# A change to a kernel

A Trainium2 kernel in raw Bass. Each change is traced through the code before it is run; then its result is given, and at the end why.

## The inputs

From the reference program:

~~~python
kernel_name = 'mk_gnn_ffn_d2_gnn_r8_3aae04'
~~~

The reference program's inputs, by name, type and shape:

~~~text
x: float32 [2500, 256]
src: int32 [40000]
dst: int32 [40000]
edge_type_8: int32 [40000]
L0_gnn_W1: float32 [8, 256, 256]
L0_gnn_self_w1: float32 [256, 256]
L0_gnn_b1: float32 [256]
L0_gnn_W2: float32 [8, 256, 256]
L0_gnn_self_w2: float32 [256, 256]
L0_gnn_b2: float32 [256]
L0_ffn_Wg: float32 [8, 256]
L0_ffn_bg: float32 [8]
L0_ffn_W1: float32 [8, 1024, 256]
L0_ffn_b1: float32 [8, 1024]
L0_ffn_W2: float32 [8, 256, 1024]
L0_ffn_b2: float32 [8, 256]
L1_gnn_W1: float32 [256, 256]
L1_gnn_b1: float32 [256]
L1_gnn_W2: float32 [256, 256]
L1_gnn_b2: float32 [256]
L1_gnn_W3: float32 [256, 128]
L1_gnn_b3: float32 [128]
L1_gnn_Wp: float32 [128, 256]
L1_gnn_bp: float32 [256]
L1_ffn_Wr: float32 [256, 8]
L1_ffn_br: float32 [8]
L1_ffn_ln_g: float32 [8, 256]
L1_ffn_ln_b: float32 [8, 256]
L1_ffn_W1: float32 [8, 256, 1024]
L1_ffn_b1: float32 [8, 1024]
L1_ffn_W2: float32 [8, 1024, 256]
L1_ffn_b2: float32 [8, 256]
~~~

## The kernel

This version passes the check below. Parts that the changes do not touch are left out, as marked.

~~~python
from collections import namedtuple
from contextlib import ExitStack, contextmanager
import concourse.bass as bass
from concourse import mybir
F32 = mybir.dt.float32
U32 = mybir.dt.uint32
F16 = mybir.dt.float16
F32R = mybir.dt.float32r
I32 = mybir.dt.int32
ALU = mybir.AluOpType
ACT = mybir.ActivationFunctionType
AX = mybir.AxisListType
P = 128
NODES = 2500
D = 256
KD = D // P
# ... lines 17 to 20 left out
ETILES = -(-EDGES // P)
EFULL = EDGES // P
EREST = EDGES - EFULL * P
ECH = -(-ETILES // P)
ELASTCH = ETILES - (ECH - 1) * P
REL = 8
GROUP = 4
GROUPS = (ETILES + TILES - 1 + TILES * (GROUP - 1)) // GROUP
PLACES = GROUPS * GROUP
# ... lines 30 to 38 left out
NARROWS = NPAD // NARROW
PER = P // NARROW
WINDOW = 6
# ... lines 42 to 48 left out
NODEW = (0, KD * D, 2 * KD * D, 2 * KD * D + KD * D // 2, 2 * KD * D + KD * D // 2 + D)
ACCW = D + 1
E = 8
H = 1024
HC = H // P
HB = H // 512
TOPK = 2
MTILES = (NPAD * TOPK + E * (P - 1)) // P
SLOTS = MTILES * P
W1E = KD * H
UNITW = KD * H
W2E = HC * D
# ... lines 61 to 68 stand in the diff
NEG = -3.0e38
RELW = KD * (REL + 1) * D
# ... lines 71 to 77 stand in the diff
    return not (isinstance(i, int) and i == 0)
class Chain:
    def __init__(self, eng, sem, base=0):
        self.eng, self.sem, self.base, self.n = eng, sem, base, 0
    def __call__(self, ins):
        ins.then_inc(self.sem, 1)
        self.n += 1
        self.eng.wait_ge(self.sem, self.base + self.n)
class Count:
    def __init__(self, sem):
        self.sem, self.base = sem, 0
# ... lines 89 to 91 left out
class Program:
    def __init__(self, nc, a, out, ctx):
        self.nc, self.a, self.out = nc, a, out
        def sb(name, shape, dt=F32):
            return ctx.enter_context(nc.sbuf_tensor(name, shape, dt))
# ... lines 97 to 104 left out
        self.gidx = [sb("gidx_relation", [P, ETILES], U32), sb("gidx_node", [P, ETILES], U32)]
# ... lines 106 to 129 left out
        self.experts_loaded = ctx.enter_context(nc.semaphore("experts_loaded"))
        self.experts_late = ctx.enter_context(nc.semaphore("experts_late"))
        self.gathered = [Count(ctx.enter_context(nc.semaphore(f"gathered{s}"))) for s in range(RINGROWS)]
        self.regathered = [Count(ctx.enter_context(nc.semaphore(f"regathered{s}"))) for s in range(BACKROWS)]
        self.added = [Count(ctx.enter_context(nc.semaphore(f"added_to_rows{s}"))) for s in range(2)]
# ... lines 135 to 137 left out
        self.pace = lambda: None
        def dram(name, shape):
            return nc.dram_tensor(name, shape, F32, kind="Internal").ap()
        self.tab_rel = dram("tab_rel", [NPAD * REL, D])
        self.tab_node = dram("tab_node", [NPAD, D])
        self.tab_half = dram("tab_half", [NPAD, D // 2])
        self.xsum = dram("x_sum", [ROWS, D])
        self.tab_counts = nc.dram_tensor("tab_counts", [TILES, P, NPAD], F16, kind="Internal").ap()
        self.split_weights = dram("split_weights", [(UNITS + LATE) // 2, P, 2 * WE])
# ... lines 147 to 156 left out
    def scoped(self, ctx, name, cols):
        self.scopes += 1
        return ctx.enter_context(self.nc.sbuf_tensor(f"{name}_{self.scopes}", [P, cols], F32))
    @contextmanager
    def relational_memory(self):
        with ExitStack() as ctx:
            halves = self.scoped(ctx, "relation_halves", 2 * RELW + 4 * D)
# ... lines 164 to 184 left out
    def count_memory(self):
        with ExitStack() as ctx:
# ... lines 187 to 193 left out
            turned = f32r("turned", 4 * D)
# ... lines 195 to 214 left out
    def run(self):
        a = self.a
        with self.relational_memory(), self.working():
            self.constants()
            self.edge_layout(self.relational(a["L0_gnn_W1"], a["L0_gnn_self_w1"]))
            self.transform(self.prep_norm, self.relation_groups(), self.tab_rel, halves=True, split=0)
            self.aggregate(self.tab_rel, self.gidx[0], D,
                           self.both(self.relational(a["L0_gnn_W2"], a["L0_gnn_self_w2"], bias=a["L0_gnn_b1"]),
                                     self.gate_weights(a["L0_ffn_WgT"], a["L0_gnn_b2"], self.wsmall[:, 0:D])),
                           0, count=True)
            self.transform(self.prep_sum, self.relation_groups(), self.tab_rel, relu=True, halves=True, split=1, degrees=True,
# ... lines 226 to 232 stand in the diff
            self.statistics(second=True)
            self.transform(self.prep_norm, self.node_groups(0), self.tab_node, halves=True, keep=True)
            for layer in range(3):
                self.node_layer(layer)
        with self.ring_memory():
            with self.working():
# ... lines 239 to 247 stand in the diff
        with self.stage_block() as (block, sem):
            masked = sem("masked")
            @block.gpsimd
            def _(pool):
                nc.gpsimd.memset(self.x[:, (TILES - 1) * D:TILES * D], 0.0)
                nc.gpsimd.memset(self.acc[:, :].rearrange("p (t w) -> p t w", w=ACCW)[:, :, D:ACCW], 0.0)
                nc.gpsimd.iota(self.iota_e[:, :], [[0, TILES], [1, E]], base=-E, channel_multiplier=0,
# ... lines 255 to 265 left out
    def fetch_x(self, sp, loaded):
        x = self.a["x"]
        xv = self.x[:, 0:(TILES - 1) * D].rearrange("p (t d) -> p t d", d=D)
        sp.dma_start(xv, x[0:(TILES - 1) * P, :].rearrange("(t p) d -> p t d", p=P)).then_inc(loaded, 16)
        sp.dma_start(self.x[0:LAST, (TILES - 1) * D:TILES * D], x[(TILES - 1) * P:NODES, :]).then_inc(loaded, 16)
        return 2
    def store_x(self, to):
        def store(sp, stored):
            sp.dma_start(to[0:NPAD, :].rearrange("(t p) d -> p t d", p=P), self.x[:, :].rearrange("p (t d) -> p t d", d=D)).then_inc(stored, 16)
            sp.dma_start(to[NPAD:ROWS, :], self.x[:, 0:D]).then_inc(stored, 16)
            return 2
        return store
    def both(self, *fetches):
        return lambda sp, loaded: sum(f(sp, loaded) for f in fetches)
    def edge_layout(self, fetch):
        nc, a = self.nc, self.a
        W = ECH * P
        with ExitStack() as ctx:
            names = ("dst", "src", "edge_type_8")
            big = self.rest
            at = [big[:, k * W:(k + 1) * W].bitcast(I32) for k in range(5)]
            raw, whole, part = at[0:3], at[3], at[4]
            col = lambda k, n=W: big[:, k:k + n]
            dstf, srcf, bucketf, narrowf, g0, key, low = (col((5 + k) * W) for k in range(7))
# ... lines 290 to 292 left out
            narrows = [col(12 * W + (ECH + 6) * PLACES + 2 * ECH * TILES + k * NARROWS, NARROWS) for k in range(2 * ECH)]
# ... lines 294 to 296 left out
            first, n, groups, base4, end4, valid4, shift, weight, of_bucket = (sc[0:TILES, 6 * ECH + k:6 * ECH + k + 1] for k in range(9))
# ... lines 298 to 305 left out
            (fetched, variance, rooted, x_loaded, padded, loaded, link, numbered, compared, bounded, counted, based, spread_ready, spread,
             keys_ready, turned, chosen, placed, ranked, done) = sem(
# ... lines 308 to 318 left out
            def _(sp):
                sp.wait_ge(padded, 3)
                for r, name in zip(raw, names):
                    full = a[name][0:EFULL * P].rearrange("(t e) -> t e", e=P)
                    for c in range(ECH):
                        k = min(P, EFULL - c * P)
                        sp.dma_start(r[0:k, c * P:(c + 1) * P], full[c * P:c * P + k, :]).then_inc(loaded, 16)
                    k = EFULL - (ECH - 1) * P
                    sp.dma_start(r[k:k + 1, (ECH - 1) * P:(ECH - 1) * P + EREST],
                                 a[name][EFULL * P:EDGES].rearrange("(t e) -> t e", t=1)).then_inc(loaded, 16)
                self.fetch_x(sp, x_loaded)
                sp.wait_ge(fetched, 16 * fetch(sp, fetched))
            @block.vector
            def _(dve):
                step = Chain(dve, link)
                v = nc.vector
                dve.wait_ge(loaded, 16 * 3 * (ECH + 1))
# ... lines 336 to 366 left out
                v.tensor_copy(groups, groups_int).then_inc(counted, 1)
# ... lines 368 to 459 left out
    def small(self, to, of, rows=KD, bias=None, bias_to=None):
        def fetch(sp, loaded):
            sp.dma_start(to.rearrange("p (k o) -> p k o", k=rows), of.rearrange("(k p) o -> p k o", p=P)).then_inc(loaded, 16)
            if bias is not None:
                row = self.bias[:, 0:bias.shape[0]] if bias_to is None else bias_to
                sp.dma_start(row, self.spread(bias)).then_inc(loaded, 16)
            return 1 + (bias is not None)
        return fetch
    def relational(self, of, self_of, bias=None):
        to, own = self.raw[:, 0:KD * REL * D], self.raw[:, KD * REL * D:RELW]
        to, of = to.rearrange("p (k r o) -> p k r o", k=KD, r=REL), of.rearrange("r (k p) o -> p k r o", p=P)
        def fetch(sp, loaded):
            for k in range(KD):
                self.pace()
                sp.dma_start(to[:, k], of[:, k]).then_inc(loaded, 16)
            self.pace()
            return KD + self.small(own, self_of, bias=bias)(sp, loaded)
# ... lines 477 to 481 left out
    def statistics(self, residual=False, second=False, fetch=None):
        nc = self.nc
        x3 = self.x[:, :].rearrange("p (t d) -> p t d", d=D)
        with self.stage_block() as (block, sem):
            link, variance, rooted, first_in, fetched, node_high = sem("link", "variance", "rooted", "first_in", "fetched", "node_high")
# ... lines 487 to 489 left out
            def _(sp):
# ... lines 491 to 504 left out
                sp.wait_ge(fetched, 16 * (n + 1))
# ... lines 506 to 531 left out
            def _(act):
                if second:
                    act.wait_ge(first_in, 16)
                    nc.scalar.activation(self.node_split[0][:, 0:NODEW[1]], self.node_raw[:, 0:NODEW[1]], ACT.Copy).then_inc(node_high, 1)
                self.root(act, variance, rooted)
                if second:
                    act.wait_ge(fetched, 16 * 9)
                    nc.scalar.activation(self.node_split[0][:, NODEW[1]:], self.node_raw[:, NODEW[1]:], ACT.Copy).then_inc(node_high, 1)
# ... lines 540 to 557 left out
    def prep_norm(self, i, s):
# ... lines 559 to 561 left out
    def prep_scaled(self, layer):
        bias, width = self.node_bias(layer), self.node_width(layer)
        def prep(i, s):
# ... lines 565 to 579 left out
    def strip_of(self, eng, layer, b):
        n = layer * TILES + b
        eng.wait_ge(self.strip_in[n % STRIPS], 16 * (n // STRIPS + 1))
# ... lines 583 to 586 left out
    def relation_groups(self):
# ... lines 588 to 595 left out
        groups = [([weights((KD * REL + k) * D, D) for k in range(KD)], D, self_term)]
# ... lines 597 to 608 left out
    def gate_groups(self):
        def put(ps, i, s):
            return self.nc.scalar.activation(self.scratch[:, bass.ds(i * E, E)], ps, ACT.Copy)
        return [([self.wgate[:, k * E:(k + 1) * E] for k in range(KD)], E, put)]
    def transform(self, *what, **how):
        with self.stage_block() as (block, sem):
            program = self.transformation(sem, *what, **how)
            @block.vector
            def _(dve):
                program.vector(dve)
            @block.gpsimd
            def _(pool):
                program.gpsimd(pool)
            @block.tensor
            def _(pe):
                program.tensor(pe)
            @block.scalar
            def _(act):
                program.scalar(act)
# ... lines 628 to 645 stand in the diff
            unit_high, unit_low, part_high, part_low, link, degree, rooted = sem(
                "unit_high", "unit_low", "part_high", "part_low", "link", "degree", "rooted")
            raw, half = ([self.units[k][:, u * UNITW:(u + 1) * UNITW] for u in range(2)] for k in range(2))
        def part(of, g):
            if g == 0:
                return of[:, KD * REL * D:RELW]
            return of[:, 0:KD * REL * D].rearrange("p (k c) -> p k c", k=KD)[:, :, (g - 1) * 512:g * 512]
        def bank(g, i, n):
            return self.ps[2 + (g if ng > 1 else i % 2)][:, 0:n]
        def vector(dve):
            v = nc.vector
            def ready(i):
                if kept and i >= 2:
                    dve.wait_ge(rows_kept, i - 1)
                prep(i, i % 2).then_inc(rows_ready, 1)
            def take(i):
                dve.wait_ge(turned, i + 1)
                if i >= 2:
                    dve.wait_ge(bank_full[ng - 1], i - 1)
                p = psT[i % 2][:, 0:chunks * P]
                if halves:
                    high, low = (r[:, 0:chunks * P] for r in self.row_halves[i % 2])
                    if relu:
                        v.tensor_single_scalar(high, p, 0.0, ALU.max).then_inc(high_ready, 1)
                    else:
                        v.tensor_copy(high, p).then_inc(high_ready, 1)
                    dve.wait_ge(high_ready, i + 1)
                    if relu:
                        v.scalar_tensor_tensor(out=low, in0=p, scalar=0.0, in1=high, op0=ALU.max, op1=ALU.subtract).then_inc(hT_ready, 1)
                    else:
                        v.tensor_tensor(low, p, high, ALU.subtract).then_inc(hT_ready, 1)
                elif relu:
# ... lines 678 to 687 stand in the diff
                                ALU.subtract).then_inc(part_low, 1)
            ready(0)
            if staged:
                low_part(0)
            for i in range(TILES):
                if i + 1 < TILES:
                    ready(i + 1)
                take(i)
# ... lines 696 to 703 stand in the diff
                    v.tensor_tensor(raw[u % 2].bitcast(F32R), raw[u % 2], half[u % 2].bitcast(F32R), ALU.subtract).then_inc(unit_low, 1)
            if degrees:
                counts = self.acc[:, :].rearrange("p (t w) -> p t w", w=ACCW)[:, :, D:ACCW]
                self.inverse_root(dve, Chain(dve, link), self.dinv, counts, 1.0, degree, rooted)
        def gpsimd(pool):
            if x_bias is not None:
                for i in range(TILES):
                    pool.wait_ge(bank_full[0], i + 1)
                    nc.gpsimd.tensor_tensor(self.x_tile(i), self.x_tile(i), x_bias, ALU.add)
            if not keep:
                return
            for i in range(TILES):
                high, low = (self.node_tile(0, i)[:, k * width:(k + 1) * width] for k in range(2))
                pool.wait_ge(bank_free[0], i + 1)
                nc.gpsimd.tensor_tensor(low, self.acc_tile(i, width), high, ALU.subtract)
        def tensor(pe):
            def turn(i):
                pe.wait_ge(rows_ready, i + 1)
                for k in range(chunks):
                    last = nc.tensor.transpose(psT[i % 2][:, k * P:(k + 1) * P], self.hn[i % 2][:, k * P:(k + 1) * P], self.ident[:, :])
                last.then_inc(turned, 1)
            def multiply(i):
                pe.wait_ge(hT_ready, i + 1)
# ... lines 727 to 742 left out
        def scalar(act):
            def load_unit(u):
                act.dma_start(raw[u % 2], self.a["ffn_units"][split * per_split + u]).then_inc(unit_in[u % 2], 16)
            def store_unit(u):
                s, w = u % 2, split * per_split + u
                act.wait_ge(unit_low, u + 1)
                to = self.split_weights[w // 2].rearrange("p (h w c) -> p h w c", h=2, w=2)[:, :, w % 2, :]
                act.dma_start(to[:, 0, :], half[s]).then_inc(unit_stored[s], 16)
                act.dma_start(to[:, 1, :], raw[s]).then_inc(unit_stored[s], 16)
            def unit_step(i):
                u = i // 2
                if i % 2 == 1:
                    if 0 <= u - 1 < per_split:
                        store_unit(u - 1)
                    if u < per_split:
                        act.wait_ge(unit_in[u % 2], 16 * (u // 2 + 1))
                        nc.scalar.activation(half[u % 2].bitcast(F32R), raw[u % 2], ACT.Copy).then_inc(unit_high, 1)
                elif 2 <= u < per_split:
                    act.wait_ge(unit_stored[u % 2], 32 * (u // 2))
                    load_unit(u)
            if staged:
                for u in range(2):
# ... lines 765 to 772 stand in the diff
                    nc.scalar.activation(self.acc_tile(i), self.hn[i % 2][:, :], ACT.Copy).then_inc(rows_kept, 1)
                for g, (_, n, put) in enumerate(groups):
                    if staged and g == 1 and i >= 2:
                        act.wait_ge(stored[i % 2], i // 2 * 16)
                    act.wait_ge(bank_full[g], i + 1)
                    last = put(bank(g, i, n), i, i % 2)
# ... lines 779 to 786 stand in the diff
                for s in range(2):
                    act.wait_ge(unit_stored[s], 32 * (per_split // 2))
            if degrees:
                self.root(act, degree, rooted)
        def sync(sp):
            fetches = fetch(sp, fetched) if fetch is not None else 0
            if keep:
# ... lines 794 to 797 left out
            if fetches:
                sp.wait_ge(fetched, 16 * fetches)
            if table is None:
                return
            if kept:
                for s in range(2):
                    sp.wait_ge(rows_kept, TILES // 2 * (s + 1))
# ... lines 805 to 810 left out
            for i in range(TILES):
# ... lines 812 to 816 left out
                else:
                    sp.dma_start(table[i * P:(i + 1) * P, :], self.acc_tile(i, width)).then_inc(stored[i % 2], 16)
# ... lines 819 to 821 left out
    def aggregate(self, table, gidx, width, fetch, split, count=False):
# ... lines 823 to 825 left out
        with self.stage_block() as (block, sem):
            onehot_ready, landed, consumed, summed, added, ones_set, fetched, unit_high, unit_low = sem(
# ... lines 828 to 830 left out
            unit_in, unit_stored = sem("unit_in", "unit_stored")
            strip_stored = [sem(f"strip_stored{s}") for s in range(2)]
            raw, high = self.late_unit
# ... lines 834 to 840 left out
            narrows = NARROWS // 2
            per_split = LATE // 2
# ... lines 843 to 848 left out
            def _(sp):
                def land(t):
                    sp.wait_ge(gathered[t % RINGROWS], before[t % RINGROWS] + 16 * (t // RINGROWS + 1))
                    sp.sem_inc(landed, 1 if t < ETILES - 1 else GROUP)
                def consume(m):
                    end = sp.value_load(self.last_group[0:1, m:m + 1], min_val=1, max_val=GROUPS)
                    sp.wait_ge(summed, end)
                    sp.sem_inc(consumed, 1)
# ... lines 857 to 859 left out
                def pace():
                    for _ in range(PACE):
                        consume(next(batches))
# ... lines 863 to 869 left out
                if n > 0:
                    sp.wait_ge(fetched, 16 * n)
            @block.scalar
            def _(act):
                def load_unit(u):
                    act.dma_start(raw, self.a["ffn_units"][first_unit + u]).then_inc(unit_in, 16)
                def store_unit(u):
                    w = first_unit + u
                    act.wait_ge(unit_low, u + 1)
                    to = self.split_weights[w // 2].rearrange("p (h w c) -> p h w c", h=2, w=2)[:, :, w % 2, :]
                    act.dma_start(to[:, 0, :], high).then_inc(unit_stored, 16)
                    act.dma_start(to[:, 1, :], raw).then_inc(unit_stored, 16)
                def take_counts(k):
# ... lines 883 to 886 left out
                    for g in range(2):
                        to = strips[b % 2][:, g * (NPAD // 2):(g + 1) * (NPAD // 2)].rearrange("p (g c) -> p g c", c=P)
                        nc.scalar.activation(to[:, :, q * NARROW:(q + 1) * NARROW],
                                             self.ps[BANKS + k % 2 * 2 + g][:, 0:half].rearrange("p (g c) -> p g c", c=NARROW),
                                             ACT.Copy).then_inc(bank_out, 1)
                    if q == PER - 1:
                        act.wait_ge(bank_out, 2 * (k + 1))
                        act.dma_start(self.tab_counts[split * narrows // PER + b], strips[b % 2]).then_inc(strip_stored[b % 2], 16)
                load_unit(0)
# ... lines 896 to 908 stand in the diff
            @block.gpsimd
            def _(pool):
                for t in range(ETILES):
                    s = t % RINGROWS
                    if t >= RINGROWS and t % GROUP == 0:
                        pool.wait_ge(consumed, (t - RINGROWS) // GROUP + 1)
                    nc.gpsimd.indirect_dma_start(rows[:, s * wide:s * wide + width], None, table,
                                                 bass.IndirectOffsetOnAxis(ap=gidx[:, t:t + 1], axis=0)).then_inc(gathered[s], 16)
            @block.vector
            def _(dve):
# ... lines 919 to 926 left out
                def add(g):
                    at = dve.value_load(self.bucket[0:1, g:g + 1], min_val=0, max_val=(TILES - 1) * ACCW)
# ... lines 929 to 933 left out
                def split_unit(u):
                    dve.wait_ge(unit_in, 16 * (u + 1))
                    nc.vector.tensor_copy(high.bitcast(F32R), raw).then_inc(unit_high, 1)
                    dve.wait_ge(unit_high, u + 1)
                    nc.vector.tensor_tensor(raw.bitcast(F32R), raw, high.bitcast(F32R), ALU.subtract).then_inc(unit_low, 1)
                def count_hots(k):
                    v, n = nc.vector, split * narrows + k
                    at = dve.value_load(self.window[0:1, n:n + 1], min_val=0, max_val=ETILES - WINDOW)
                    if k >= 2:
                        dve.wait_ge(count_full, (k - 1) * WINDOW)
                    low = self.src_low[:, bass.ds(at, WINDOW)].rearrange("p (s c) -> p s c", c=1).broadcast_to([P, WINDOW, P])
                    v.tensor_tensor(src_hots[k % 2].rearrange("p (s c) -> p s c", s=WINDOW), places_low, low, ALU.is_equal).then_inc(src_hot, 1)
# ... lines 946 to 969 left out
            def _(pe):
# ... lines 971 to 982 left out
                for g in range(GROUPS):
# ... lines 984 to 988 left out
                    pe.sem_inc(self.gate, 1)
# ... lines 990 to 996 left out
    def gathering(self, sem, table, width):
        nc = self.nc
        gidx, rows = self.gidx[1], self.rows
        onehot_ready, landed, consumed, summed, added = sem("onehot_ready", "landed", "consumed", "summed", "added")
        gathered, before = [g.sem for g in self.regathered], [g.base for g in self.regathered]
        for s, g in enumerate(self.regathered):
            g.base += 16 * len(range(s, ETILES, BACKROWS))
        def sync(sp):
            def land(t):
                sp.wait_ge(gathered[t % BACKROWS], before[t % BACKROWS] + 16 * (t // BACKROWS + 1))
                sp.sem_inc(landed, 1 if t < ETILES - 1 else GROUP)
            for t in range(BACKROWS - GROUP):
                land(t)
            for m in range(BATCHES):
                end = sp.value_load(self.last_group[0:1, m:m + 1], min_val=1, max_val=GROUPS)
                sp.wait_ge(summed, end)
                sp.sem_inc(consumed, 1)
                for t in range((m - 1) * GROUP + BACKROWS, min(m * GROUP + BACKROWS, ETILES)):
                    land(t)
        def gpsimd(pool):
            for t in range(ETILES):
# ... lines 1018 to 1020 left out
                nc.gpsimd.indirect_dma_start(rows[:, s * width:(s + 1) * width], None, table,
                                             bass.IndirectOffsetOnAxis(ap=gidx[:, t:t + 1], axis=0)).then_inc(gathered[s], 16)
        def vector(dve):
# ... lines 1024 to 1033 left out
            for g in range(GROUPS):
                if g + HOTROWS - 1 < GROUPS:
                    onehots(g + HOTROWS - 1)
                at = dve.value_load(self.bucket[0:1, g:g + 1], min_val=0, max_val=(TILES - 1) * ACCW)
# ... lines 1038 to 1057 left out
    def node_layer(self, layer):
# ... lines 1059 to 1062 left out
        chunks = width // P
        weights = self.node_weights(layer + 1)
        groups = self.project_groups() if final else self.node_groups(layer + 1)
# ... lines 1066 to 1070 left out
        with self.stage_block() as (block, sem):
            gather = self.gathering(sem, self.node_table(layer), width)
            move = self.transformation(sem, self.prep_scaled(layer), groups, None if final else self.node_table(layer + 1), relu=True,
                                       chunks=chunks, halves=True)
# ... lines 1075 to 1094 left out
            def _(act):
# ... lines 1096 to 1106 left out
                def turned_high(b):
# ... lines 1108 to 1110 left out
                    nc.scalar.activation(self.row_halves[b % 2][0][:, 0:width], self.hT[b % 2][:, 0:width], ACT.Copy).then_inc(high_ready, 1)
# ... lines 1112 to 1130 left out
            def _(dve):
# ... lines 1132 to 1137 left out
                def whole_row(b):
# ... lines 1139 to 1141 left out
                    v.scalar_tensor_tensor(out=self.hn[b % 2][:, 0:width], in0=psD[b % 2][:, 0:width], scalar=self.dinv[:, b:b + 1],
                                           in1=self.low_sum[b % 2][:, 0:width], op0=ALU.mult, op1=ALU.add).then_inc(rows_ready, 1)
                def turned_low(b):
# ... lines 1145 to 1151 left out
                    dve.wait_ge(high_ready, b + 1)
                    v.tensor_tensor(low[:, 0:width], whole[:, 0:width], high[:, 0:width], ALU.subtract).then_inc(turned_ready, 1)
                def next_low(b):
# ... lines 1155 to 1162 left out
                    high, low = (self.node_tile(layer + 1, b)[:, k * wide:(k + 1) * wide] for k in range(2))
                    v.scalar_tensor_tensor(out=low, in0=psM[b % 2][:, 0:wide], scalar=self.dinv[:, b:b + 1], in1=high,
                                           op0=ALU.mult, op1=ALU.subtract).then_inc(row_done, 1)
# ... lines 1166 to 1176 left out
                with self.when(dve, False):
                    gather.vector(dve)
                    move.vector(dve)
                    if final:
# ... lines 1181 to 1183 left out
                        x_bias = self.wsmall[:, D:2 * D].rearrange("p (t d) -> p t d", t=1).broadcast_to([P, TILES, D])
                        v.tensor_tensor(x3, x3, x_bias, ALU.add)
            @block.tensor
            def _(pe):
                def dense(b, tiles):
                    to = psD[b % 2][:, 0:2 * width]
                    if tiles[0] == 0:
                        if b >= 2:
                            pe.wait_ge(rows_ready, b - 1)
# ... lines 1193 to 1202 left out
                def turn(b):
                    pe.wait_ge(rows_ready, b + 1)
                    if b >= 2:
                        pe.wait_ge(whole_ready, chunks * (b - 1))
# ... lines 1207 to 1228 left out
                with self.when(pe, False):
                    gather.tensor(pe)
                    move.tensor(pe)
    @contextmanager
    def when(self, eng, exact):
# ... lines 1234 to 1270 stand in the diff
        names = ("eq", "oh1", "oh2", "m2nd", "both", "tot", "sa", "sb", "excl", "pos")
        eq, oh1, oh2, rest, both, tot, sa, sb_, excl, pos = (sc[:, (k + 1) * n:(k + 2) * n] for k in range(len(names)))
        L = sc[:, 0:n]
        at = (len(names) + 1) * n
        m1, m2, i1, i2, t1, t2 = (sc[:, at + k * TILES:at + (k + 1) * TILES] for k in range(6))
        at += 6 * TILES
        nt, ea, eb, ts, gb = (sc[:, at + k * E:at + (k + 1) * E] for k in range(5))
        at += 5 * E
        ni = sc[:, at:at + E].bitcast(I32)
        row = [sc[0:1, at + E + k * MTILES:at + E + (k + 1) * MTILES] for k in range(2)]
        g3 = lambda t: t.rearrange("p (t e) -> p t e", e=E)
        over = lambda t: t.rearrange("p (t o) -> p t o", o=1).broadcast_to([P, TILES, E])
        per = lambda t: t.rearrange("p (o e) -> p o e", o=1).broadcast_to([P, TILES, E])
# ... lines 1284 to 1287 left out
        at = 2 * TILES * width + TILES * MTILES
        number, hi, lo, where = (self.x[:, at + k * TILES:at + (k + 1) * TILES] for k in range(4))
        spare, empty, found = self.x[:, at + 4 * TILES:at + 4 * TILES + 1], eqh[:, 0:MTILES], eqh[:, MTILES:2 * MTILES]
        lows = [self.slots[:, u * half * P:(u + 1) * half * P] for u in range(2)]
        with self.stage_block() as (block, sem):
            link, loaded, bias_in, to_exp, exp_done, masked, ranked, numbered, low_ready, unit_done = sem(
                "link", "loaded", "bias_in", "to_exp", "exp_done", "masked", "ranked", "numbered", "low_ready", "unit_done")
# ... lines 1295 to 1300 left out
            def _(sp):
                sp.dma_start(gb, self.spread(self.a[("L0_ffn_bg", "L1_ffn_br")[m]])).then_inc(loaded, 16)
                for e in range(RING):
                    self.fetch_bias(sp, m, e, bias_in)
# ... lines 1305 to 1313 stand in the diff
                act.wait_ge(to_exp, 1)
                if m == 0:
                    nc.scalar.activation(t1, t1, ACT.Exp).then_inc(exp_done, 1)
                else:
                    nc.scalar.activation(L, L, ACT.Exp).then_inc(exp_done, 1)
            @block.vector
            def _(dve):
# ... lines 1321 to 1328 left out
                dve.wait_ge(loaded, 16)
                step(v.tensor_tensor(g3(L), g3(L), per(gb), ALU.add))
                if m == 1:
                    step(v.tensor_reduce(m1, g3(L), AX.X, ALU.max))
                    v.tensor_tensor(g3(L), g3(L), over(m1), ALU.subtract).then_inc(to_exp, 1)
# ... lines 1334 to 1342 left out
                if m == 0:
                    v.tensor_tensor(t1, m2, m1, ALU.subtract).then_inc(to_exp, 1)
# ... lines 1345 to 1421 left out
    def fetch_bias(self, eng, m, e, loaded):
        s = e % RING
        row = self.a[f"L{m}_ffn_b12"][e:e + 1, :].to_broadcast([P, BIASW])
        eng.dma_start(self.acc[:, s * BIASW:(s + 1) * BIASW], row).then_inc(loaded, 16)
    def expert_norm(self):
        return [self.hn[0][:, k * E * KD:(k + 1) * E * KD] for k in range(2)]
    def experts(self, m, to):
# ... lines 1429 to 1432 left out
        with ExitStack() as memory, self.stage_block() as (block, sem):
            halves = self.scoped(memory, "halves", SLOTCOLS)
# ... lines 1435 to 1447 left out
            x_turned, x_step, xT_ready, h_full, h_ready, h_turned, g_ready, hT_ready, y_full, y_summed, y_ready = sem(
                "x_turned", "x_step", "xT_ready", "h_full", "h_ready", "h_turned", "g_ready", "hT_ready", "y_full", "y_summed", "y_ready")
            expert_ready, refilled = sem("expert_ready", "refilled")
            x_steps = 3 if affine else 1
            def expert(eng, i):
                return eng.value_load(self.texp[0:1, bass.ds(i, 1)], min_val=0, max_val=E - 1)
            def weights(slot, half, at, n):
                return self.big[:, bass.ds(slot * WE + (half * RING * WE + at), n)].bitcast(F32R)
            @block.sync
# ... lines 1457 to 1465 stand in the diff
                    sp.sem_inc(self.gate, 1)
                    self.load_split(sp, e, m * (E - RING) + e - RING, refilled)
                    self.fetch_bias(sp, m, e, refilled)
                    sp.wait_ge(refilled, 32 * (e + 1 - RING))
                    sp.sem_inc(expert_ready, 1)
            @block.gpsimd
            def _(pool):
                def gather(i):
                    if i >= XROWS:
                        pool.wait_ge(x_turned, i - XROWS + 1)
                    nc.gpsimd.indirect_dma_start(xin[i % XROWS], None, self.tab_node,
# ... lines 1477 to 1492 left out
            def _(pe):
# ... lines 1494 to 1504 left out
                def up(i, e):
                    slot = e % RING
                    pe.wait_ge(expert_ready, e + 1)
                    pe.sem_inc(self.gate, 1)
                    pe.wait_ge(xT_ready, i + 1)
                    for b in range(HB):
                        for k in range(KD):
                            last = products(psH[b][:, :], [x[:, k * P:(k + 1) * P] for x in (xT_high, xT_low)], slot,
                                            k * H + b * 512, 512, k == 0, k == KD - 1)
                    last.then_inc(h_full, 1)
                def turn_h(i):
                    pe.wait_ge(h_ready, i + 1)
                    for c in range(HC):
                        last = nc.tensor.transpose(psG[c // 4][:, (c % 4) * P:(c % 4 + 1) * P], h[:, c * P:(c + 1) * P], self.ident[:, :])
                    last.then_inc(h_turned, 1)
                def down(i, e):
                    slot = e % RING
                    for c in range(HC):
                        if c % (HC // 2) == 0:
                            pe.wait_ge(hT_ready, i * 2 + (1 + c // (HC // 2)))
# ... lines 1525 to 1531 stand in the diff
                up(0, owner[0])
                turn_x(1)
                turn_h(0)
                for i in range(1, MTILES):
# ... lines 1536 to 1544 left out
            def _(dve):
                def take_x(i):
                    e = expert(dve, i) if affine else None
                    dve.wait_ge(x_turned, i + 1)
                    if affine:
                        for k in range(KD):
                            nc.vector.tensor_scalar(xT[:, k * P:(k + 1) * P], psX[:, k * P:(k + 1) * P], lng[:, bass.ds(e * KD + k, 1)],
                                                    lnb[:, bass.ds(e * KD + k, 1)], ALU.mult, ALU.add).then_inc(x_step, 1)
# ... lines 1553 to 1556 left out
                    nc.vector.tensor_tensor(xT_low, whole, xT_high, ALU.subtract).then_inc(xT_ready, 1)
                def take_low(i):
                    for b in range(2):
                        dve.wait_ge(g_ready, i * 2 + (b + 1))
                        nc.vector.tensor_tensor(hT_low[:, b * 512:(b + 1) * 512], hT[:, b * 512:(b + 1) * 512],
                                                hT_high[:, b * 512:(b + 1) * 512], ALU.subtract).then_inc(hT_ready, 1)
# ... lines 1563 to 1577 left out
                dve.sem_inc(y_summed, 1)
# ... lines 1579 to 1591 left out
            def _(act):
# ... lines 1593 to 1599 left out
                def scale_y(i):
# ... lines 1601 to 1604 left out
                    nc.scalar.activation(yout[s], ysum[s], ACT.Copy, scale=self.wslot[:, i:i + 1]).then_inc(y_ready, 1)
# ... lines 1606 to 1610 left out
def kernel(**inputs):
# ... lines 1612 to 1615 left out
    arrays = {k: given[k] for k in (
# ... lines 1617 to 1619 left out
    arrays["L0_ffn_WgT"] = given["L0_ffn_Wg"].T
    arrays["L0_ffn_W1t"] = given["L0_ffn_W1"].transpose(0, 2, 1)
    arrays["L0_ffn_W2t"] = given["L0_ffn_W2"].transpose(0, 2, 1)
    arrays["L1_ffn_W1t"] = given["L1_ffn_W1"]
    arrays["L1_ffn_W2t"] = given["L1_ffn_W2"]
    for m in range(2):
        arrays[f"L{m}_ffn_b12"] = np.concatenate([given[f"L{m}_ffn_b1"], given[f"L{m}_ffn_b2"]], axis=1)
    arrays["L1_gnn_bT"] = np.concatenate([given[f"L1_gnn_b{k}"].reshape(-1, P).T for k in (1, 2, 3)], axis=1)
# ... lines 1628 to 1638 stand in the diff
    out = nc.dram_tensor("out", (ROWS, D), F32, kind="ExternalOutput").ap()
    build(nc, a, out)
    r = run_bass_kernel_spmd(nc, [{f"in_{k}": v for k, v in arrays.items()}], core_ids=[0])
    return r.results[0]["out"][0:NODES]
~~~

## The check

Each version is built for the chip and then run in the instruction-level simulator with its race detector on. The run must end, and the outputs must be finite and agree with the reference within bounds. A version can fail by a data race, a semaphore race, a deadlock, NaN or inf, wrong values, a read of memory that it has not written, or a refusal by the build. The simulator fills memory that was never written with NaN and refuses most reads of bytes that still belong to an earlier tile.

## Change 1, to the kernel above

~~~diff
--- before.py
+++ after.py
@@ -61,8 +61,8 @@
 WE = W1E + W2E
 RING = E // 2
 UNITS = 2 * (E - RING) * 2
-LATE = RING * 2
-LATESTEP = 24
+LATE = 2 * RING * 2
+LATESTEP = 12
 BIASW = H + D
 ROWS = NPAD + P
 EPS = 1e-5
@@ -71,7 +71,6 @@
 SCRATCH = 4 * D + H
 SLOTCOLS = max(HOTROWS * GROUP * P, 2 * H + 2 * D)
 PACE = 3
-PIECE = 1024
 SET = 36
 Programs = namedtuple("Programs", "vector gpsimd tensor scalar sync freed")
 def later(i):
@@ -226,7 +225,7 @@
                            x_bias=self.wsmall[:, 0:D])
         with self.ring_memory():
             with self.working():
-                self.aggregate(self.tab_rel, self.gidx[0], D, self.first_experts(0), 1)
+                self.aggregate(self.tab_rel, self.gidx[0], D, lambda sp, loaded: 0, 1)
                 self.mixture(0)
             self.experts(0, self.xsum)
         with self.working(), self.count_memory():
@@ -239,9 +238,8 @@
                 self.mixture(1)
             self.experts(1, self.out)
     def mixture(self, m):
-        self.statistics(residual=m == 0, fetch=self.first_split if m else None)
-        self.transform(self.prep_norm, self.gate_groups(), self.tab_node, kept=True, fetch=self.store_x((self.xsum, self.out)[m]),
-                       experts=0 if m == 0 else None)
+        self.statistics(residual=m == 0, fetch=lambda eng: self.first_split(eng, m))
+        self.transform(self.prep_norm, self.gate_groups(), self.tab_node, kept=True, fetch=self.store_x((self.xsum, self.out)[m]))
         self.route(m)
     def constants(self):
         nc = self.nc
@@ -628,18 +626,17 @@
             @block.sync
             def _(sp):
                 program.sync(sp)
-    def transformation(self, sem, prep, groups, table, relu=False, chunks=KD, halves=False, kept=False, fetch=None, experts=None, keep=False, split=None, degrees=False, x_bias=None):
+    def transformation(self, sem, prep, groups, table, relu=False, chunks=KD, halves=False, kept=False, fetch=None, keep=False, split=None, degrees=False, x_bias=None):
         nc = self.nc
         ng = len(groups)
         width = groups[-1][1]
         staged = table is self.tab_rel
         deep = 2 if ng == 1 else 1
         psT = self.ps[0:2]
-        rows_ready, turned, hT_ready, high_ready, rows_kept, fetched, weights_high = sem(
-            "rows_ready", "turned", "hT_ready", "high_ready", "rows_kept", "fetched", "weights_high")
+        rows_ready, turned, hT_ready, high_ready, rows_kept, fetched = sem(
+            "rows_ready", "turned", "hT_ready", "high_ready", "rows_kept", "fetched")
         stored = [sem(f"stored{s}") for s in range(2)]
         bank_full, bank_free = ([sem(f"{n}{g}") for g in range(ng)] for n in ("bank_full", "bank_free"))
-        pieces = RING * WE // PIECE
         per_split = UNITS // 2
         if staged:
             unit_in, unit_stored = ([sem(f"{n}{s}") for s in range(2)] for n in ("unit_in", "unit_stored"))
@@ -678,10 +675,6 @@
                     v.tensor_single_scalar(self.hT[i % 2][:, 0:chunks * P], p, 0.0, ALU.max).then_inc(hT_ready, 1)
                 else:
                     v.tensor_copy(self.hT[i % 2][:, 0:chunks * P], p).then_inc(hT_ready, 1)
-            def low_piece(n):
-                if n < pieces:
-                    dve.wait_ge(weights_high, n + 1)
-                    v.tensor_tensor(self.low_of(n).bitcast(F32R), self.low_of(n), self.high_of(n), ALU.subtract)
             def low_part(g):
                 dve.wait_ge(part_high, g + 1)
                 v.tensor_tensor(part(self.relw[1], g).bitcast(F32R), part(self.raw, g), part(self.relw[0], g).bitcast(F32R),
@@ -696,8 +689,6 @@
                 if staged and i == 0:
                     for g in range(1, ng):
                         low_part(g)
-                if experts is not None and i:
-                    low_piece(i - 1)
                 if staged and i % 2 == 0 and 2 <= i < 2 * per_split + 2:
                     u = i // 2 - 1
                     dve.wait_ge(unit_high, u + 1)
@@ -765,8 +756,6 @@
                     load_unit(u)
                 for g in range(ng):
                     nc.scalar.activation(part(self.relw[0], g).bitcast(F32R), part(self.raw, g), ACT.Copy).then_inc(part_high, 1)
-            if experts is not None:
-                act.wait_ge(self.experts_loaded, 16 * 2 * RING * (experts + 1))
             for i in range(TILES):
                 if kept:
                     act.wait_ge(rows_ready, i + 1)
@@ -779,8 +768,6 @@
                     if keep:
                         last = nc.scalar.activation(self.node_tile(0, i)[:, 0:n], bank(g, i, n), ACT.Identity, scale=self.dinv[:, i:i + 1])
                     last.then_inc(bank_free[g], 1)
-                if experts is not None and i < pieces:
-                    nc.scalar.activation(self.high_of(i), self.low_of(i), ACT.Copy).then_inc(weights_high, 1)
                 if staged:
                     unit_step(i)
             if staged:
@@ -896,13 +883,14 @@
                 for k in range(narrows):
                     take_counts(k)
                     u = k // (LATESTEP // 2)
-                    if k % (LATESTEP // 2) == LATESTEP // 2 - 4 and u < per_split:
+                    if k % (LATESTEP // 2) == LATESTEP // 2 - 3 and u < per_split:
                         store_unit(u)
                     if k % (LATESTEP // 2) == LATESTEP // 2 - 1 and u + 1 < per_split:
                         act.wait_ge(unit_stored, 32 * (u + 1))
                         load_unit(u + 1)
-                for u in range(narrows // (LATESTEP // 2), per_split):
-                    store_unit(u)
+                act.wait_ge(unit_stored, 32 * (per_split - 1))
+                load_unit(per_split - 1)
+                store_unit(per_split - 1)
                 act.wait_ge(unit_stored, 32 * per_split)
                 for s in range(2):
                     act.wait_ge(strip_stored[s], 16 * (narrows // PER // 2))
@@ -1234,37 +1222,15 @@
         uncounted = eng.value_load(self.uncounted[0:1, 0:1], min_val=0, max_val=1)
         with eng.If(uncounted == (0 if exact else 1)):
             yield
-    def high(self, slot, n=WE):
-        return self.big[:, slot * WE:slot * WE + n].bitcast(F32R)
-    def low(self, slot):
-        return self.big[:, (RING + slot) * WE:(RING + slot + 1) * WE]
-    def high_of(self, n):
-        at = n % (WE // PIECE) * PIECE
-        return self.high(n // (WE // PIECE))[:, at:at + PIECE]
-    def low_of(self, n):
-        at = n % (WE // PIECE) * PIECE
-        return self.low(n // (WE // PIECE))[:, at:at + PIECE]
-    def fetch_expert(self, eng, m, e, loaded):
-        a, pre, to = self.a, f"L{m}_ffn_", self.low(e % RING)
-        self.pace()
-        eng.dma_start(to[:, 0:W1E].rearrange("p (k h) -> p k h", k=KD), a[pre + "W1t"][e].rearrange("(k p) h -> p k h", p=P)).then_inc(loaded, 16)
-        self.pace()
-        eng.dma_start(to[:, W1E:WE].rearrange("p (c d) -> p c d", c=HC), a[pre + "W2t"][e].rearrange("(c p) d -> p c d", p=P)).then_inc(loaded, 16)
     def load_split(self, eng, e, n, loaded):
         to = self.big[:, :].rearrange("p (h s w) -> p s h w", h=2, s=RING)[:, e % RING]
         eng.dma_start(to, self.split_weights[n].rearrange("p (h w) -> p h w", h=2)).then_inc(loaded, 16)
-    def first_split(self, eng):
+    def first_split(self, eng, m):
         for e in range(RING // 2):
-            self.load_split(eng, e, UNITS // 2 + e, self.experts_loaded)
-    def second_split(self, eng):
+            self.load_split(eng, e, UNITS // 2 + (1 - m) * RING + e, self.experts_loaded)
+    def second_split(self, eng, m):
         for e in range(RING // 2, RING):
-            self.load_split(eng, e, UNITS // 2 + e, self.experts_late)
-    def first_experts(self, m):
-        def fetch(eng, _=None):
-            for e in range(RING):
-                self.fetch_expert(eng, m, e, self.experts_loaded)
-            return 0
-        return fetch
+            self.load_split(eng, e, UNITS // 2 + (1 - m) * RING + e, self.experts_late)
     def route(self, m):
         nc, n = self.nc, TILES * E
         sc = self.scratch
@@ -1305,9 +1271,8 @@
                 if m == 1:
                     for to, name in zip(self.expert_norm(), ("L1_ffn_lngT", "L1_ffn_lnbT")):
                         sp.dma_start(to, self.a[name]).then_inc(bias_in, 16)
-                if m == 1:
-                    self.second_split(sp)
-                    sp.wait_ge(self.experts_loaded, 16 * (2 * RING + RING // 2))
+                self.second_split(sp, m)
+                sp.wait_ge(self.experts_loaded, 16 * (m + 1) * (RING // 2))
                 sp.wait_ge(bias_in, 16 * (RING + 2 * m))
             @block.scalar
             def _(act):
@@ -1457,9 +1422,8 @@
             def _(sp):
                 for s in range(XROWS):
                     sp.wait_ge(x_in[s], x_before[s] + 16)
-                if m == 1:
-                    sp.wait_ge(self.experts_late, 16 * (RING // 2))
-                    sp.sem_inc(expert_ready, RING // 2)
+                sp.wait_ge(self.experts_late, 16 * (m + 1) * (RING // 2))
+                sp.sem_inc(expert_ready, RING // 2)
                 for e in range(RING, E):
                     end = sp.value_load(self.texp[0:1, MTILES + e - RING:MTILES + e - RING + 1], min_val=1, max_val=MTILES + 1)
                     sp.wait_ge(y_summed, end)
@@ -1525,7 +1489,7 @@
                         last = products(psY[i % 2][:, 0:D], [x[:, c * P:(c + 1) * P] for x in (hT_high, hT_low)], slot,
                                         W1E + c * D, D, c == 0, c == HC - 1)
                     last.then_inc(y_full, 1)
-                pe.sem_inc(expert_ready, RING if m == 0 else RING // 2)
+                pe.sem_inc(expert_ready, RING // 2)
                 pe.sem_inc(y_full, 1)
                 owner = [expert(pe, 0), expert(pe, 1)]
                 turn_x(0)
@@ -1628,11 +1592,12 @@
     for k, name in (("g", "L1_ffn_ln_g"), ("b", "L1_ffn_ln_b")):
         arrays[f"L1_ffn_ln{k}T"] = given[name].reshape(E, KD, P).transpose(2, 0, 1).reshape(P, E * KD)
     units = []
-    for m, e in [(m, e) for m in range(2) for e in range(RING, E)] + [(1, e) for e in range(RING)]:
+    for m, e in [(m, e) for m in range(2) for e in range(RING, E)] + [(m, e) for m in (1, 0) for e in range(RING)]:
         units.append(arrays[f"L{m}_ffn_W1t"][e].reshape(KD, P, H).transpose(1, 0, 2).reshape(P, UNITW))
         units.append(arrays[f"L{m}_ffn_W2t"][e].reshape(HC, P, D).transpose(1, 0, 2).reshape(P, UNITW))
     arrays["ffn_units"] = np.stack(units)
-    del arrays["L1_ffn_W1t"], arrays["L1_ffn_W2t"]
+    for m in range(2):
+        del arrays[f"L{m}_ffn_W1t"], arrays[f"L{m}_ffn_W2t"]
     arrays = {k: np.ascontiguousarray(v) for k, v in arrays.items()}
     nc = bacc.Bacc("TRN2", target_bir_lowering=False, num_devices=1)
     a = {k: nc.dram_tensor(f"in_{k}", v.shape, mybir.dt.from_np(v.dtype), kind="ExternalInput").ap() for k, v in arrays.items()}
~~~

### Trace

1. Hunks in order.
- `LATE` goes from 8 to 16 and `LATESTEP` from 24 to 12. This sizes `split_weights` and sets the late-unit counts. `PIECE` goes.
- `run`: the second `aggregate` gets a fetch that returns 0. `mixture` passes `first_split(eng, m)` for both m and drops `experts=`.
- `transformation`: `experts`, `weights_high`, `pieces`, `low_piece`, the ACT wait on `experts_loaded` and the ACT piece copies go.
- `aggregate` ACT: the store trip moves from -4 to -3, and the tail loads and stores the last unit.
- Helpers `high`, `low`, `high_of`, `low_of`, `fetch_expert` and `first_experts` go. The `load_split` indices become `UNITS // 2 + (1 - m) * RING + e`.
- `route` SP: second split for both m, and a new `experts_loaded` threshold.
- `experts`: SP waits `experts_late` and adds 2 for both m; PE adds 2.
- Host: `ffn_units` gains expert weights of m=0, and the L0 arrays are deleted.

2. Sizes. E=8, RING=4, UNITS=2*4*2=16, LATE=16. `split_weights` has (16+16)//2 = 16 entries. The host list holds experts (0,4..7), (1,4..7), (1,0..3), (0,0..3), two units each: 32 units, with expert pair n at units 2n and 2n+1. Entries 0..3 are m=0 high experts, 4..7 m=1 high, 8..11 m=1 low and 12..15 m=0 low. `load_split` reads 8+(1-m)*4+e: for m=1, 8..11; for m=0, 12..15. Refills use `m * (E - RING) + e - RING`: 0..3 and 4..7. All agree, and the last index is 15 of 16.

3. Who writes entries 12..15 before they are read? Staged transforms cover `split * per_split + u` with `UNITS // 2` = 8 each: units 0..15. `aggregate` has `per_split = LATE // 2` = 8. The line defining `first_unit` is left out. As the name for two splits it covers 16..23 and 24..31, so 12..15 come from the second aggregate. That block ends with `act.wait_ge(unit_stored, 32 * per_split)` = 256, so all sixteen writes have landed before the block closes and `statistics` of m=0 issues reads. The Trainium skill says a full completion count means the data has landed. Closed under that reading.

4. ACT loop in `aggregate`. NODES=2500 gives 20 tiles and NPAD=2560. `self.ps[...][:, 0:half]` holds ten groups of NARROW columns in a 512-column bank. 64 would need 640, and the old tail `range(narrows // 12, 4)` fits 40 narrows, so NARROW=32 is consistent: 80 narrows, 40 per split.
- Step LATESTEP//2 = 6. Stores occur at k%6==3: k=3,9,15,21,27,33,39, units 0..6.
- Loads occur at k%6==5: k=5,11,...,35, units 1..6. Before the loop, unit 0.
- Tail: wait 32*7=224, load unit 7, store unit 7. `store_unit(7)` waits `unit_low` 8. Final wait is 256.
Every unit is loaded and stored once. At k=39 u is 6, so the loop issues exactly seven stores and 224 is reachable. Is there a gap where unit 7 is loaded in the loop too? k=41 would be needed, and k stops at 39. Closed.

5. Buffer reuse of `raw` and `high`. `load_unit(u+1)` overwrites `raw` after `unit_stored` reaches 32*(u+1), both stores of u complete. DVE writes `high` only after `unit_in` 16*(u+2), which follows that load. At k=5 the wait is 32, at k=17 it is 96, at k=35 it is 192; only one pair is in flight each time, so no partial count from another DMA can fill it. The tail keeps the pattern.

6. Can DVE and ACT block each other? `split_unit(u)` waits `unit_in` u+1. Its call sites are among the left-out lines, so the exact group is unseen. ACT blocks at k=6u+3 for `unit_low` u+1. With two pairs of count banks in turn, DVE can run up to about two narrows past a blocked ACT. The load of unit u has been issued at k=6u-1, four narrows earlier. If the call scales with LATESTEP around its middle, the split falls near k=6u+3, within reach. Unit 7 is loaded after count 39, and DVE must still have a group or a tail for it. The 40000 edges in tiles of 128 suggest about 313 edge tiles, hence (313+19+60)//4=98 groups; unit 7 at 84 plus a half step is 90, below 98. The printed lines show no cycle, but this point rests on unseen call sites.

7. Pacing. `first_experts` called `self.pace()` eight times, each consuming three batches. The new lambda calls none. Is `consumed` still raised for all batches? The `batches` iterator and what follows the fetch are left out. The first aggregate fetches with another number of paces, so the rest of the iterator must be drained by the block whatever the count. The lambda takes `(sp, loaded)` as called, and `if n > 0` skips the wait for 0.

8. `experts_loaded`. m=0: `first_split` issues e=0,1 for +32, and route SP waits 16*1*2=32. m=1: two more, and the wait is 64. The old transform wait 16*8 is gone with its block, and no printed line keeps an old threshold. The `experts_late` counts: m=0 two loads, wait 32; m=1 wait 64. Between the m=0 wait and the m=1 loads lie whole blocks, so the increments are ordered.

9. `big` slots in m=0. `load_split` writes both halves of slots 0,1 during `statistics`, and of 2,3 during `route`. Previously the low half was filled in aggregate and the high half in the gate transform, so the whole of `big` was already allocated in those stages. If `late_unit` shares `big` in the second aggregate, its last access is covered by the 256 wait. The high and low halves match those `weights` reads at `half * RING * WE`.

10. `expert_ready` in m=0. PE adds 2, SP adds 2 after `experts_late` 32, then one per refill. `up` with e=2 waits 3 and needs SP's +2. e=0,1 are covered by route's `experts_loaded` wait. Refill e=4 waits `y_summed` from value_load, then overwrites slot 0, and `refilled` 32*(e+1-4)=32 matches two DMAs. The old m=1 path has the same arithmetic, and neither count involves m.

11. Names removed. `experts` builds weight views from `self.big` directly, `weights_high` appears only in removed lines, and `ffn_units` is stacked before the L0 arrays are deleted. `fetch_expert` was their printed reader. The fetch lambda in `mixture` takes one argument, as `first_split(self, eng)` did.

12. Weighing. Indices, unit coverage and thresholds all close. The riskiest new access is the m=0 read of entries 12..15, closed by `act.wait_ge(unit_stored, 32 * per_split)`. The remaining risk is a hang from DVE's unseen `split_unit` schedule at the halved step. The forecast is that this version passes.

Verdict before the run: it passes the check (chance of passing: 80 in 100).

### Result

The version passed the check. It also gave the right result on a Trainium2 chip.

## Why change 1 passed

A near version failed with a data race:

~~~text
RaceCondition: Single-core race (core 0)
WRITE(split_weights) without proper synchronization with prior op WRITE(split_weights) that updates set1_15 to 208, but this WRITE only waited on set1_15 >= 192 since its last clear or decrement (4 increments before that are not counted). Both are SDMA packets (numbered per (queue, engine) ring, over the whole run, in the order their producers registered them): prior is packets on HWDGE queue of Activation (qActDynamicHW) engines 0,1,2,3,4,5,6,7,8,9,10,11,12,13,14,15 (#53 on engine 0); current is packets on HWDGE queue of Activation (qActDynamicHW) engines 0,1,2,3,4,5,6,7,8,9,10,11,12,13,14,15 [cut]
[cut]
~~~

From that version to this one:

~~~diff
--- before.py
+++ after.py
@@ -889,6 +889,7 @@
                         act.wait_ge(unit_stored, 32 * (u + 1))
                         load_unit(u + 1)
-                for u in range(narrows // (LATESTEP // 2), per_split):
-                    store_unit(u)
+                act.wait_ge(unit_stored, 32 * (per_split - 1))
+                load_unit(per_split - 1)
+                store_unit(per_split - 1)
                 act.wait_ge(unit_stored, 32 * per_split)
                 for s in range(2):
~~~

The place most easily broken was the tail of the late-unit loop in `aggregate`. With 40 narrows per split (NARROW=32, inferred since its line is left out) and `LATESTEP // 2` = 6, stores fall at k = 3, 9, ..., 39. So the loop stores units 0 to 6. Loads at k = 5, ..., 35 bring in units 1 to 6, so only unit 7 remains. The tail waits `32 * (per_split - 1)` = 224, then loads and stores unit 7 once.

The near version kept `for u in range(narrows // (LATESTEP // 2), per_split)`, which is `range(6, 8)`. It stored unit 6 again, to the same `split_weights` bytes, without waiting for the first store. The message fits. The last wait before it was 192 = 32 * 6, made at k = 35 before the load of unit 6. The prior write raises the semaphore to 208 = 192 + 16, the first DMA of unit 6's first store. The semaphore `set1_15` is likely `unit_stored`.

The near version also never loaded unit 7, so `store_unit(7)` would wait for `unit_low` 8; that is not run.

The rule comes from the message and a skill page: two DMAs writing the same bytes are not ordered by sharing one queue; a wait on the first one's full completion count orders them.

The trace in hindsight. The forecast was right. Step 4 decided it: stores at k = 3 to 39 cover units 0 to 6, and the tail handles only unit 7, after a wait for 224. Step 5 adds the reuse order of `raw` and `high`. Step 3 rested on the left-out line for `first_unit`. Step 4 inferred NARROW=32, which the near version's 192 and 208 support. Step 6 guessed about 313 edge tiles and 98 groups, with `split_unit` call sites unseen; step 7 left out how `batches` drains. The pass settles that these neither hang nor misplace units in this kernel, though it does not confirm the guessed counts.

To carry over. When a loop's step changes and a tail loop finishes the leftover items, list which items the body loads and stores for the new step, then check that the tail covers exactly the rest, loads included, with no item stored twice.
